# A change to a kernel

A Trainium2 kernel in Tile. Each change is traced through the code before it is run; then its result is given, and at the end why.

## The inputs

From the reference program:

~~~python
kernel_name = 'mk_conv_attn_hybrid_d2_conv_nhwc96_b0d37e'
~~~

The reference program's inputs, by name, type and shape:

~~~text
x: float32 [4, 64, 64, 96]
L0_conv_ln_gamma: float32 [96]
L0_conv_ln_beta: float32 [96]
L0_conv_W_in: float32 [96, 4896]
L0_conv_b_in: float32 [4896]
L0_conv_W_out: float32 [96, 96]
L0_conv_b_out: float32 [96]
L1_attn_Wqkv: float32 [96, 288]
L1_attn_bqkv: float32 [288]
L1_attn_Wff: float32 [96, 96]
L1_attn_bff: float32 [96]
L1_ffn_W1: float32 [384, 96]
L1_ffn_b1: float32 [384]
L1_ffn_W2: float32 [96, 384]
L1_ffn_b2: float32 [96]
~~~

## The kernel

This version passes the check below.

~~~python
from contextlib import ExitStack
import concourse.bass as bass
import concourse.tile as tile
from concourse import mybir
from concourse.masks import make_identity
from concourse._compat import with_exitstack
F32 = mybir.dt.float32
F32R = mybir.dt.float32r
F16 = mybir.dt.float16
F8 = mybir.dt.float8e5
AF = mybir.ActivationFunctionType
ALU = mybir.AluOpType
AX = mybir.AxisListType
P = 128
B, H, W, C = 4, 64, 64, 96
L = H * W
S = 16
CA = C + 1
J = 4
TC = P * J
NCH = L // TC
N = B * NCH
NCG = C // 32
NSH = S // 4
NT = NCG * NSH
G = 32
GR = C // G
HEADS = 6
D = C // HEADS
HID = 4 * C
NK = HID // P
A0, B0, C0 = 3 * C, 3 * C + C * S, 3 * C + 2 * C * S
FRONT = -22
GN0, GN_EVERY = 22, 6
FFN0 = 15
XBUFS = 2 * NCH + 5
DRAIN_EVERY = 2
@with_exitstack
def conv_attn_hybrid_kernel(
    ctx: ExitStack,
    tc: tile.TileContext,
    x: bass.AP,
    ln_gamma: bass.AP,
    ln_beta: bass.AP,
    w_in: bass.AP,
    b_in: bass.AP,
    w_out: bass.AP,
    b_out: bass.AP,
    wqkv: bass.AP,
    bqkv: bass.AP,
    wff: bass.AP,
    bff: bass.AP,
    w1: bass.AP,
    b1: bass.AP,
    w2: bass.AP,
    b2: bass.AP,
    out: bass.AP,
):
    nc = tc.nc
    PSUM = bass.MemoryType.PSUM
    ctx.enter_context(tc.manual_schedule())
    const = ctx.enter_context(tc.tile_pool(name="const", bufs=1))
    big = ctx.enter_context(tc.tile_pool(name="big", bufs=2))
    work = ctx.enter_context(tc.tile_pool(name="work", bufs=2))
    small = ctx.enter_context(tc.tile_pool(name="small", bufs=4))
    psum = ctx.enter_context(tc.tile_pool(name="psum", bufs=1, space=PSUM))
    BANKS = {"A": 2, "B": 1, "C": 1, "Y": 1, "M": 2, "G": 1}
    def bank(tag, shape, name):
        return psum.tile(shape, F32, tag=tag, name=name, bufs=BANKS[tag])
    x_v = x.rearrange("b h w c -> b (h w c)").rearrange(
        "b (i j p c) -> b i p j c", i=NCH, p=P, j=J
    )
    out_v = out.rearrange("b h w c -> b (h w c)").rearrange(
        "b (i j p c) -> b i p j c", i=NCH, p=P, j=J
    )
    xt = {}
    def load_x(b, i):
        t = big.tile([P, J, C], F32, tag="x", name=f"x_{b}_{i}", bufs=XBUFS)
        nc.sync.dma_start(t, x_v[b, i])
        xt[b, i] = t
    for i in range(NCH):
        load_x(0, i)
    gam = const.tile([C, 1], F32, name="gam")
    nc.scalar.dma_start(gam, ln_gamma.unsqueeze(1))
    bet = const.tile([C, 1], F32, name="bet")
    nc.scalar.dma_start(bet, ln_beta.unsqueeze(1))
    raw0 = big.tile([C, A0], F32, tag="x", name="raw0", bufs=XBUFS)
    nc.scalar.dma_start(raw0, w_in[:, 0:A0])
    raws, brows = {}, {}
    for k, c0 in enumerate((B0, A0, C0)):
        for cg in range(NCG):
            t = big.tile([C, 32 * S], F32, tag="xat", name=f"raw{k}{cg}", bufs=NCH + 2)
            n0 = c0 + cg * 32 * S
            nc.scalar.dma_start(t, w_in[:, n0 : n0 + 32 * S])
            raws[k, cg] = t
        brows[k] = work.tile([NCG, 32 * S], F32, tag="ch", name=f"brow{k}", bufs=6)
        nc.scalar.dma_start(
            brows[k], b_in[c0 : c0 + C * S].rearrange("(g n) -> g n", g=NCG)
        )
    b_dug = const.tile([C, 3], F32, name="b_dug")
    for k in range(3):
        nc.scalar.dma_start(b_dug[:, k : k + 1], b_in[k * C : (k + 1) * C].unsqueeze(1))
    ident = const.tile([P, P], F32, name="ident")
    make_identity(nc, ident)
    ones = const.tile([P, P], F32, name="ones")
    nc.gpsimd.memset(ones, 1.0)
    def blocks(name, heads, width, value):
        t = const.tile([C, heads, width], F32, name=name)
        nc.gpsimd.memset(t, value)
        nc.gpsimd.affine_select(
            out=t, in_=t, compare_op=ALU.is_ge, fill=0.0, base=0,
            pattern=[[-width, heads], [0, width]], channel_multiplier=1,
        )
        nc.gpsimd.affine_select(
            out=t, in_=t, compare_op=ALU.is_ge, fill=0.0, base=width - 1,
            pattern=[[width, heads], [0, width]], channel_multiplier=-1,
        )
        return t.rearrange("p h d -> p (h d)")
    third = blocks("third", G, GR, 1.0 / GR)
    mhalf = const.tile([P, J], F32, name="mhalf")
    nc.gpsimd.memset(mhalf, -0.5)
    def split_high(dst, src):
        nc.scalar.copy(dst[0:C, 0], src)
    def split_low(dst, src, engine):
        engine.tensor_tensor(dst[0:C, 1], src, dst[0:C, 0].bitcast(F32), ALU.subtract)
    def split_copies(dst):
        v = dst.bitcast(F32)
        nc.sync.dma_start(v[C:P, 0], v[64:C, 0])
        nc.sync.dma_start(v[C:P, 1], v[64:C, 1])
        nc.sync.dma_start(v[0:64, 2], v[0:64, 0])
        nc.sync.dma_start(v[64:P, 2], v[0:64, 1])
    def split_rows(xs, xl, lo):
        nc.sync.dma_start(xl[0:64, :].bitcast(F32), lo[0:64, :].bitcast(F32))
        nc.sync.dma_start(xl[64:P, :].bitcast(F32), lo[0:64, :].bitcast(F32))
        nc.sync.dma_start(xs[C:P, :].bitcast(F32), lo[64:C, :].bitcast(F32))
    def project(ps, wt, split):
        xs, xl = split
        for n, mv in enumerate((xs, xs, xl)):
            nc.tensor.matmul(ps, lhsT=wt[:, n], rhs=mv, start=(n == 0), stop=(n == 2))
    bets = const.tile([P, 2], F32R, name="bets")
    betl = const.tile([P, 2], F32R, name="betl")
    betlo = const.tile([C, 2], F32R, name="betlo")
    nc.scalar.copy(bets[0:C, :], bet.to_broadcast([C, 2]))
    nc.gpsimd.tensor_tensor(
        betlo, bet.to_broadcast([C, 2]), bets[0:C, :].bitcast(F32), ALU.subtract
    )
    split_rows(bets, betl, betlo)
    w_dug = const.tile([P, 3, 3 * C], F32R, name="w_dug")
    split_high(w_dug, raw0)
    split_low(w_dug, raw0, nc.gpsimd)
    split_copies(w_dug)
    w_bac = [const.tile([P, 3, NCG, NSH * P], F32R, name=f"w_{k}") for k in range(3)]
    b_bac = const.tile([P, 3, NCG, NSH], F32, name="b_bac")
    def cols(k, cg):
        return (
            w_bac[k][:, :, cg].rearrange("k n (s c) -> k n s c", s=S),
            raws[k, cg].rearrange("k (c s) -> k s c", s=S),
        )
    def high(k):
        for cg in range(NCG):
            split_high(*cols(k, cg))
    def low(k, engine):
        for cg in range(NCG):
            split_low(*cols(k, cg), engine)
        split_copies(w_bac[k].rearrange("k n g c -> k n (g c)"))
    def bias_dug():
        ps = bank("Y", [C, 3, 2], "dug_ps")
        for k in range(3):
            project(ps[:, k], w_dug[:, :, k * C : (k + 1) * C], (bets, betl))
        nc.vector.tensor_tensor(b_dug, b_dug, ps[:, :, 0], ALU.add)
    betd = []
    for nm, t in (("s", bets), ("l", betl)):
        m = const.tile([P, NCG, 4], F32R, name=f"betd_{nm}")
        nc.gpsimd.memset(m.bitcast(F32), 0.0)
        for cg in range(NCG):
            nc.gpsimd.tensor_copy(m[:, cg, cg : cg + 1], t[:, 0:1].bitcast(F32))
        betd.append(m)
    def bias(k):
        ps = bank("Y", [4, NSH * P], f"bias_ps{k}")
        for cg in range(NCG):
            for n, t in enumerate((betd[0], betd[0], betd[1])):
                nc.tensor.matmul(
                    ps, lhsT=t[:, cg, :], rhs=w_bac[k][:, n, cg],
                    start=(cg == 0 and n == 0), stop=(cg == NCG - 1 and n == 2),
                )
        row = work.tile([NCG, NSH * P], F32, tag="ch", name=f"bias{k}", bufs=6)
        nc.vector.tensor_tensor(
            row.rearrange("g (s c) -> g s c", s=S),
            ps[0:NCG].rearrange("g (s c) -> g s c", s=S),
            brows[k].rearrange("g (c s) -> g s c", s=S), ALU.add,
        )
        t_ps = bank("C", [P, NSH, NCG], f"biast_ps{k}")
        for sh in range(NSH):
            nc.tensor.transpose(
                t_ps[:, sh, :], row[:, sh * P : (sh + 1) * P], ident[:NCG, :NCG]
            )
        nc.vector.tensor_copy(b_bac[:, k], t_ps.rearrange("p h g -> p g h"))
    w_o = const.tile([CA, C], F32, name="w_o")
    nc.scalar.dma_start(w_o[0:C, :], w_out)
    nc.scalar.dma_start(w_o[C:CA, :], b_out.unsqueeze(0))
    w_qkv = const.tile([CA, 3 * C], F32, name="w_qkv")
    nc.scalar.dma_start(w_qkv[0:C, :], wqkv)
    nc.scalar.dma_start(w_qkv[C:CA, :], bqkv.unsqueeze(0))
    w_ff = const.tile([C, C], F32, name="w_ff")
    nc.scalar.dma_start(w_ff, wff)
    w_qt = const.tile([CA, CA], F32, name="w_qt")
    kvff = const.tile([CA, C], F32, name="kvff")
    nc.scalar.dma_start(kvff[C:CA, :], bff.unsqueeze(0))
    w1_q = const.tile([C, HID], F8, name="w1_q")
    w2_q = const.tile([P, NK, C], F8, name="w2_q")
    b1_q = const.tile([P, NK], F32, name="b1_q")
    b2_q = const.tile([P, C], F32, name="b2_q")
    w1_sb = big.tile([P, NK, C], F32, tag="x", name="w1_sb", bufs=XBUFS)
    nc.scalar.dma_start(w1_sb, w1.rearrange("(m p) k -> p m k", p=P))
    w2_sb = big.tile([C, HID], F32, tag="x", name="w2_sb", bufs=XBUFS)
    nc.scalar.dma_start(w2_sb, w2)
    b1_sb = big.tile([NK, P], F32, tag="x", name="b1_sb", bufs=XBUFS)
    nc.scalar.dma_start(b1_sb, b1.rearrange("(m p) -> m p", p=P))
    b2_sb = big.tile([P, C], F32, tag="x", name="b2_sb", bufs=XBUFS)
    nc.scalar.dma_start(b2_sb, b2.partition_broadcast(P))
    def weights_attention():
        nc.gpsimd.memset(w_qt[C:CA, :], 0.0)
        nc.gpsimd.memset(w_qt[C:CA, C:CA], 1.0)
        ps = bank("Y", [C, CA], "wq_ps")
        nc.tensor.transpose(ps, w_qkv[:, 0:C], ident[:CA, :CA])
        nc.vector.tensor_copy(w_qt[0:C, :], ps)
    def weights_ffn1():
        ps = bank("Y", [C, HID], "w1_ps")
        for m in range(NK):
            nc.tensor.transpose(ps[:, m * P : (m + 1) * P], w1_sb[:, m, :], ident)
        nc.vector.tensor_copy(w1_q, ps, saturate=False)
    def weights_ffn2():
        ps = bank("Y", [P, NK, C], "w2_ps")
        for m in range(NK):
            nc.tensor.transpose(ps[:, m, :], w2_sb[:, m * P : (m + 1) * P], ident[:C, :C])
        nc.vector.tensor_copy(w2_q, ps, saturate=False)
    def weights_bias():
        ps = bank("Y", [P, NK], "b1_ps")
        nc.tensor.transpose(ps, b1_sb, ident[:NK, :NK])
        b1_8 = small.tile([P, NK], F8, tag="b1_8", name="b1_8", bufs=1)
        nc.vector.tensor_copy(b1_8, ps, saturate=False)
        nc.vector.tensor_copy(b1_q, b1_8)
        b2_8 = small.tile([P, C], F8, tag="b2_8", name="b2_8", bufs=1)
        nc.vector.tensor_copy(b2_8, b2_sb, saturate=False)
        nc.vector.tensor_copy(b2_q, b2_8)
    yg = const.tile([CA, TC], F32, name="yg")
    nc.gpsimd.memset(yg[C:CA, :], 1.0)
    xa_t = []
    for r in range(2):
        t = const.tile([P, J, CA], F32, tag=f"xa{r}", name=f"xa{r}")
        nc.gpsimd.memset(t[:, :, C:CA], 1.0)
        xa_t.append(t)
    fold = const.tile([P, 32], F32, name="fold")
    hmask = []
    def late_constants():
        nc.gpsimd.tensor_tensor(fold, ident[:, 0:32], ident[:, 32:64], ALU.add)
        nc.gpsimd.tensor_tensor(fold, fold, ident[:, 64:96], ALU.add)
        nc.gpsimd.tensor_tensor(fold, fold, ident[:, 96:128], ALU.add)
        hmask.append(blocks("hmask", HEADS, D, D ** -0.5))
    gram_ps = bank("G", [CA, CA], "gram")
    nc.vector.memset(gram_ps, 0.0)
    def rsqrt(dst, var, eps):
        nc.gpsimd.tensor_scalar(dst, var, eps, None, ALU.add)
        nc.gpsimd.tensor_tensor(dst, dst, mhalf[:, : dst.shape[1]], ALU.pow)
    class LayerNorm:
        def __init__(self, eps, nm):
            self.eps, self.nm = eps, nm
        def stats(self, src):
            st = small.tile([P, J, 6], F32, tag="st", name=f"st_{self.nm}")
            self.mv = small.tile([P, J, 2], F32, tag="mv", name=f"mv_{self.nm}")
            for j in range(J):
                nc.vector.bn_stats(st[:, j, :], src[:, j, :])
            for j in range(J):
                nc.vector.bn_aggr(self.mv[:, j, :], st[:, j, :])
        def rstd(self):
            self.r = small.tile([P, J], F32, tag="rstd", name=f"rstd_{self.nm}")
            rsqrt(self.r, self.mv[:, :, 1], self.eps)
        def apply(self, dst, src):
            nmr = small.tile([P, J], F32, tag="nmr", name=f"nmr_{self.nm}")
            nc.vector.scalar_tensor_tensor(
                nmr, self.mv[:, :, 0], -1.0, self.r, ALU.mult, ALU.mult
            )
            for j in range(J):
                nc.scalar.activation(
                    dst[:, j, 0:C], src[:, j, :], AF.Identity,
                    bias=nmr[:, j : j + 1], scale=self.r[:, j : j + 1],
                )
        def apply_vector(self, dst, src):
            for j in range(J):
                nc.vector.tensor_scalar(
                    dst[:, j, 0:C], src[:, j, :], self.mv[:, j, 0:1], self.r[:, j : j + 1],
                    ALU.subtract, ALU.mult,
                )
    gn = {}
    def flat(t):
        return t.rearrange("p j c -> p (j c)")
    steps = {}
    def at(step, fn, *args):
        steps.setdefault(step, []).append((fn, args))
    class GroupNorm:
        def __init__(self, b):
            self.b = b
            self.mv = small.tile([C, 2], F32, tag="gmv", name=f"gmv_{b}", bufs=2)
        def transpose(self, n, tag):
            self.ps = bank(tag, [C, TC], f"gx_ps_{self.b}_{n}")
            for j in range(J):
                nc.tensor.transpose(
                    self.ps[:, j * P : (j + 1) * P], xt[self.b, n][:, j, :], ident
                )
        def stats(self, n):
            if n == 0:
                self.st = small.tile([C, NCH, 6], F32, tag="gst", name="gst_0", bufs=1)
            nc.vector.bn_stats(self.st[:, n, :], self.ps)
        def aggregate(self):
            nc.vector.bn_aggr(self.mv, self.st)
        def first(self):
            self.transpose(0, "B")
            t = small.tile([C, 1], F32, tag="gc", name=f"gc_{self.b}", bufs=2)
            nc.scalar.activation(self.ps, self.ps, AF.Copy, accum_out=t)
            self.c = small.tile([C, 1], F32, tag="gmc", name=f"gmc_{self.b}", bufs=2)
            nc.scalar.activation(self.c, t, AF.Copy, scale=-1.0 / TC)
            self.s = small.tile([C, 2, NCH], F32, tag="gsq", name=f"gsq_{self.b}", bufs=2)
        def sums(self, n):
            self.transpose(n, "B")
            for k, fn in enumerate((AF.Identity, AF.Square)):
                nc.scalar.activation(
                    self.ps, self.ps, fn, bias=self.c if k == 0 else 0.0,
                    accum_out=self.s[:, k, n : n + 1],
                )
        def moments(self):
            t = small.tile([C, 2], F32, tag="gt", name=f"gt_{self.b}", bufs=2)
            nc.vector.tensor_reduce(t, self.s, AX.X, ALU.add)
            nc.vector.tensor_scalar_mul(t, t, 1.0 / L)
            nc.vector.tensor_tensor(self.mv[:, 0:1], t[:, 0:1], self.c, ALU.subtract)
            nc.vector.tensor_tensor(t[:, 0:1], t[:, 0:1], t[:, 0:1], ALU.mult)
            nc.vector.tensor_tensor(self.mv[:, 1:2], t[:, 1:2], t[:, 0:1], ALU.subtract)
        def mean(self):
            ps = bank("M", [C, 2], f"gm_ps_{self.b}")
            nc.tensor.matmul(ps[:, 0:1], lhsT=third, rhs=self.mv[:, 0:1], start=True, stop=True)
            self.m = small.tile([C, 2], F32, tag="gm", name=f"gm_{self.b}", bufs=2)
            nc.vector.tensor_copy(self.m[:, 0:1], ps[:, 0:1])
            w = small.tile([C, 1], F32, tag="gw", name=f"gw_{self.b}", bufs=2)
            nc.vector.tensor_tensor(w, self.mv[:, 0:1], self.m[:, 0:1], ALU.subtract)
            nc.vector.scalar_tensor_tensor(
                w, w, w, self.mv[:, 1:2], ALU.mult, ALU.add
            )
            self.w = w
        def root(self):
            ps = bank("M", [C, 2], f"gv_ps_{self.b}")
            nc.tensor.matmul(ps[:, 0:1], lhsT=third, rhs=self.w, start=True, stop=True)
            v = small.tile([C, 1], F32, tag="gv", name=f"gv_{self.b}", bufs=2)
            nc.vector.tensor_scalar(v, ps[:, 0:1], 1e-5, None, ALU.add)
            nc.gpsimd.tensor_tensor(self.m[:, 1:2], v, mhalf[0:C, 0:1], ALU.pow)
        def diagonal(self):
            self.dg = small.tile([C, 2, C], F32, tag="gdg", name=f"gdg_{self.b}", bufs=1)
            for k in range(2):
                nc.scalar.activation(
                    self.dg[:, k, :], ident[0:C, 0:C], AF.Copy, scale=self.m[:, k : k + 1]
                )
        def spread(self):
            ps = bank("M", [P, 2, C], f"gmr_ps_{self.b}")
            nc.tensor.matmul(
                ps.rearrange("p k c -> p (k c)"), lhsT=ones[0:C, :],
                rhs=self.dg.rearrange("p k c -> p (k c)"), start=True, stop=True,
            )
            t = small.tile([P, 2, C], F32, tag="gmr", name=f"gmr_{self.b}", bufs=2)
            nc.scalar.copy(t, ps)
            gn[self.b] = [t[:, k, :].unsqueeze(1).to_broadcast([P, J, C]) for k in range(2)]
    def gn_first():
        q = GroupNorm(0)
        for n in range(NCH):
            q.transpose(n, "AM"[n % 2])
            q.stats(n)
        q.aggregate()
        q.mean()
        q.root()
        q.diagonal()
        q.spread()
    def group_norm(b, s0):
        q = {}
        def make():
            q["g"] = GroupNorm(b)
            q["g"].first()
        def call(name, *args):
            getattr(q["g"], name)(*args)
        at(s0 + GN0 - 6, make)
        for n in range(NCH):
            at(s0 + GN0 + GN_EVERY * n - 8, load_x, b, n)
            at(s0 + GN0 + GN_EVERY * n, call, "sums", n)
        e = s0 + GN0 + GN_EVERY * (NCH - 1) + 1
        for n, name in enumerate(("moments", "mean", "root", "diagonal", "spread")):
            at(e + n, call, name)
    split, rep, gate = {}, {}, {}
    def front(b, i, s0):
        nm = f"{b}_{i}"
        v, ln = {}, LayerNorm(1e-3, f"c_{nm}")
        def centre():
            v["t"] = big.tile([P, J, C], F32, tag="z", name=f"z_{nm}")
            nc.gpsimd.tensor_tensor(v["t"], xt[b, i], gn[b][0], ALU.subtract)
        def scale():
            nc.gpsimd.tensor_tensor(v["t"], v["t"], gn[b][1], ALU.mult)
        def transpose():
            v["ps"] = bank("M", [C, TC], f"xnt_ps_{nm}")
            for j in range(J):
                nc.tensor.transpose(v["ps"][:, j * P : (j + 1) * P], v["t"][:, j, :], ident)
        def high():
            v["xs"] = work.tile([P, TC], F32R, tag="xs", name=f"xs_{nm}")
            nc.scalar.activation(v["xs"][0:C, :], v["ps"], AF.Copy, scale=gam)
        def low():
            lo = work.tile([C, TC], F32R, tag="lo", name=f"lo_{nm}", bufs=1)
            v["xl"] = work.tile([P, TC], F32R, tag="xl", name=f"xl_{nm}")
            nc.vector.scalar_tensor_tensor(
                lo, v["ps"], gam, v["xs"][0:C, :].bitcast(F32), ALU.mult, ALU.subtract
            )
            split_rows(v["xs"], v["xl"], lo)
            split[b, i] = v["xs"], v["xl"]
        def copies(tag, src):
            for cg in range(NCG):
                t = work.tile([P, TC], F32, tag=tag, name=f"{tag}_{nm}_{cg}", bufs=5)
                for q in range(4):
                    nc.sync.dma_start(t[q * 32 : (q + 1) * 32, :], src[cg * 32 : (cg + 1) * 32, :])
                rep[tag, b, i, cg] = t
        def proj(k):
            ps = v["ps"] = bank("M", [C, TC], f"dug{k}_ps_{nm}")
            project(ps, w_dug[:, :, k * C : (k + 1) * C], split[b, i])
        def d_out():
            v["d"] = work.tile([C, TC], F32, tag="d", name=f"d_{nm}", bufs=1)
            nc.scalar.activation(v["d"], v["ps"], AF.Identity, bias=b_dug[:, 2:3])
            copies("d4", v["d"])
        def du_out():
            du = work.tile([C, TC], F32, tag="du", name=f"du_{nm}", bufs=1)
            nc.vector.scalar_tensor_tensor(
                du, v["ps"], b_dug[:, 0:1], v["d"], ALU.add, ALU.mult
            )
            copies("du4", du)
        def gate_out():
            gate[b, i] = work.tile([C, TC], F32, tag="gate", name=f"gate_{nm}")
            nc.scalar.activation(gate[b, i], v["ps"], AF.Sigmoid, bias=b_dug[:, 1:2])
        s = s0 + FRONT
        at(s, centre)
        at(s + 1, scale)
        at(s + 5, lambda: ln.stats(v["t"]))
        at(s + 6, ln.rstd)
        at(s + 7, lambda: ln.apply(v["t"], v["t"]))
        at(s + 10, transpose)
        at(s + 11, high)
        at(s + 11, low)
        at(s + 14, proj, 2)
        at(s + 15, d_out)
        at(s + 15, proj, 0)
        at(s + 16, du_out)
        at(s + 16, proj, 1)
        at(s + 17, gate_out)
    state = {}
    class Tile:
        def __init__(self, k):
            self.g, r = divmod(k, NT)
            self.sh, self.cg = divmod(r, NCG)
            self.b, self.i = divmod(self.g, NCH)
            self.nm = f"{self.b}_{self.i}_{self.sh}_{self.cg}"
            self.cols = slice(self.sh * P, (self.sh + 1) * P)
        def proj(self, tag, wt):
            ps = bank(tag, [P, TC], f"{tag}ps_{self.nm}")
            project(ps, wt[:, :, self.cg, self.cols], split[self.b, self.i])
            return ps
        def bias(self, k):
            return b_bac[:, k, self.cg, self.sh : self.sh + 1]
        def b_proj(self):
            self.b_ps = self.proj("B", w_bac[0])
        def b_copy(self):
            self.bu = work.tile([P, TC], F32, tag="bu", name=f"bu_{self.nm}", bufs=4)
            nc.scalar.activation(self.bu, self.b_ps, AF.Identity, bias=self.bias(0))
        def b_mul(self):
            nc.gpsimd.tensor_tensor(
                self.bu, self.bu, rep["du4", self.b, self.i, self.cg], ALU.mult
            )
        def a_proj(self):
            self.a_ps = self.proj("A", w_bac[1])
        def a_mul(self):
            nc.vector.scalar_tensor_tensor(
                self.a_ps, self.a_ps, self.bias(1), rep["d4", self.b, self.i, self.cg],
                ALU.add, ALU.mult,
            )
        def scan(self):
            self.h = work.tile([P, TC], F32, tag="h", name=f"h_{self.nm}", bufs=3)
            nc.vector.tensor_tensor_scan(
                self.h, self.a_ps, self.bu,
                0.0 if self.i == 0 else state[self.sh, self.cg], ALU.mult, ALU.add,
            )
        def keep(self):
            if self.i < NCH - 1:
                st = small.tile(
                    [P, 1], F32, tag=f"state{self.sh}{self.cg}", name=f"state_{self.nm}", bufs=2
                )
                nc.scalar.copy(st, self.h[:, TC - 1 : TC])
                state[self.sh, self.cg] = st
        def c_proj(self):
            self.c_ps = self.proj("C", w_bac[2])
        def c_mul(self):
            self.ch = work.tile([P, TC], F32, tag="ch", name=f"ch_{self.nm}", bufs=6)
            nc.vector.scalar_tensor_tensor(
                self.ch, self.c_ps, self.bias(2), self.h, ALU.add, ALU.mult
            )
    tiles = {}
    y_ps = {}
    def state_sum(b, i, sh):
        g = b * NCH + i
        if sh == 0:
            y_ps[g] = bank("Y", [C, TC], f"y_ps_{b}_{i}")
        for cg in range(NCG):
            nc.tensor.matmul(
                y_ps[g][cg * 32 : (cg + 1) * 32, :], lhsT=fold,
                rhs=tiles.pop(g * NT + NCG * sh + cg).ch,
                start=(sh == 0), stop=(sh == NSH - 1),
                tile_position=(0, 32 * cg), skip_group_check=True,
            )
    xat = {}
    def tail(b, i, s0):
        nm = f"{b}_{i}"
        v, ln = {}, LayerNorm(1e-5, f"a_{nm}")
        t, xa = xt[b, i], xa_t[i % 2]
        def gated():
            nc.vector.tensor_tensor(
                yg[0:C, :], y_ps.pop(b * NCH + i), gate.pop((b, i)), ALU.mult
            )
        def project_out():
            ps = v["ps"] = bank("M", [P, J, C], f"o_ps_{nm}")
            for j in range(J):
                nc.tensor.matmul(
                    ps[:, j, :], lhsT=yg[:, j * P : (j + 1) * P], rhs=w_o, start=True, stop=True
                )
        def residual():
            nc.vector.tensor_tensor(t, v["ps"], t, ALU.add)
        def gram():
            ps = v["ps"] = bank("M", [CA, J, P], f"xat_ps_{nm}")
            for j in range(J):
                nc.tensor.transpose(ps[:, j, :], xa[:, j, :], ident)
            for j in range(J):
                nc.tensor.matmul(
                    gram_ps, lhsT=xa[:, j, :], rhs=xa[:, j, :], start=False,
                    stop=(i == NCH - 1 and j == J - 1), skip_group_check=True,
                )
        def keep():
            xat[b, i] = big.tile([CA, J, P], F32, tag="xat", name=f"xat_{nm}", bufs=NCH + 2)
            nc.scalar.copy(xat[b, i], v["ps"])
        at(s0 + 1, gated)
        at(s0 + 2, project_out)
        at(s0 + 3, residual)
        at(s0 + 4, lambda: ln.stats(t))
        at(s0 + 5, ln.rstd)
        at(s0 + 6, lambda: ln.apply(xa, t))
        at(s0 + 7, gram)
        at(s0 + 8, keep)
    rmat = {}
    def attn_matrix(b, s0):
        v = {}
        def gram_out():
            v["g"] = work.tile([CA, CA], F32, tag="g_sb", name=f"g_sb_{b}", bufs=1)
            nc.vector.tensor_copy(v["g"], gram_ps)
            nc.vector.memset(gram_ps, 0.0)
        def mm(shape, nm, lhsT, rhs):
            v["ps"] = bank("M", shape, f"{nm}_ps_{b}")
            nc.tensor.matmul(v["ps"], lhsT=lhsT, rhs=rhs, start=True, stop=True)
        def gk():
            mm([CA, C], "gk", v["g"], w_qkv[:, C : 2 * C])
            v["gk"] = work.tile([CA, C], F32, tag="gk", name=f"gk_{b}", bufs=1)
            nc.vector.tensor_copy(v["gk"], v["ps"])
        def kv():
            mm([C, C], "kv", w_qkv[:, 2 * C : 3 * C], v["gk"])
            v["kv"] = work.tile([C, C], F32, tag="kv", name=f"kv_{b}", bufs=1)
            nc.vector.tensor_tensor(
                v["kv"], v["ps"], hmask[0], ALU.mult
            )
        def ff():
            mm([C, C], "f", v["kv"], w_ff)
            nc.vector.tensor_copy(kvff[0:C, :], v["ps"])
        def r():
            mm([CA, C], "r", w_qt, kvff)
            rmat[b] = work.tile([CA, C], F32, tag="rmat", name=f"rmat_{b}")
            nc.vector.tensor_copy(rmat[b], v["ps"])
        for n, fn in enumerate((gram_out, gk, kv, ff, r)):
            at(s0 + 8 + n, fn)
    def ffn(b, i, s0, drain):
        nm = f"{b}_{i}"
        v, ln = {}, LayerNorm(1e-5, f"f_{nm}")
        t = xt[b, i]
        def attention():
            ps = v["ps"] = bank("A" if drain else "M", [P, J, C], f"a_ps_{nm}")
            xa = xat.pop((b, i))
            for j in range(J):
                nc.tensor.matmul(
                    ps[:, j, :], lhsT=xa[:, j, :], rhs=rmat[b], start=True, stop=True
                )
        def residual():
            nc.vector.tensor_tensor(t, v["ps"], t, ALU.add)
        def apply():
            v["xn"] = work.tile([P, J, C], F32, tag="xn2", name=f"xn2_{nm}", bufs=1)
            (ln.apply_vector if drain else ln.apply)(v["xn"], t)
        def transpose():
            ps = bank("B" if drain else "M", [C, TC], f"xq_ps_{nm}")
            for j in range(J):
                nc.tensor.transpose(ps[:, j * P : (j + 1) * P], v["xn"][:, j, :], ident)
            v["xq"] = work.tile([C, TC], F8, tag="xq", name=f"xq_{nm}")
            nc.scalar.activation(v["xq"], ps, AF.Copy, saturate=False)
        def hidden(m):
            v["h", m] = bank(("C", "Y", "M")[m] if drain else "M", [P, TC], f"h_ps{m}_{nm}")
            nc.tensor.matmul(
                v["h", m], lhsT=w1_q[:, m * P : (m + 1) * P], rhs=v["xq"], start=True, stop=True
            )
        def relu(m):
            if m == 0:
                v["hq"] = work.tile([P, NK, TC], F8, tag="hq", name=f"hq_{nm}", bufs=1)
            h16 = work.tile([P, TC], F16, tag="h16", name=f"h16_{m}_{nm}")
            nc.scalar.copy(h16, v["h", m])
            hr = work.tile([P, TC], F16, tag="hr", name=f"hr_{m}_{nm}")
            bias = b1_q[:, m : m + 1]
            if drain:
                nc.vector.tensor_scalar(hr, h16, bias, 0.0, ALU.add, ALU.max)
            else:
                nc.scalar.activation(hr, h16, AF.Relu, bias=bias)
            v["hr", m] = hr
        def quant(m):
            nc.scalar.activation(v["hq"][:, m, :], v["hr", m], AF.Copy, saturate=False)
        def project_out():
            ps = v["ps"] = bank("M", [P, J, C], f"y2_ps_{nm}")
            for j in range(J):
                for m in range(NK):
                    nc.tensor.matmul(
                        ps[:, j, :], lhsT=v["hq"][:, m, j * P : (j + 1) * P], rhs=w2_q[:, m, :],
                        start=(m == 0), stop=(m == NK - 1),
                    )
        def round_out():
            v["y16"] = work.tile([P, J, C], F16, tag="y16", name=f"y16_{nm}", bufs=1)
            nc.scalar.copy(v["y16"], v["ps"])
        def bias_out():
            v["yb"] = work.tile([P, J, C], F16, tag="yb", name=f"yb_{nm}", bufs=1)
            nc.gpsimd.tensor_tensor(
                v["yb"], v["y16"], b2_q.unsqueeze(1).to_broadcast([P, J, C]), ALU.add
            )
        def store():
            o = work.tile([P, J, C], F32, tag="o", name=f"o_{nm}", bufs=1)
            nc.gpsimd.tensor_tensor(o, t, v["yb"], ALU.add)
            nc.sync.dma_start(out_v[b, i], o)
        at(s0, attention)
        at(s0 + 1, residual)
        at(s0 + 2, lambda: ln.stats(t))
        at(s0 + 3, ln.rstd)
        at(s0 + 4, apply)
        at(s0 + 5, transpose)
        for m in range(NK):
            at(s0 + 6 + m, hidden, m)
            at(s0 + 7 + m, relu, m)
            at(s0 + 7 + m + drain, quant, m)
        at(s0 + 10 + drain, project_out)
        at(s0 + 11 + drain, round_out)
        at(s0 + 12 + drain, bias_out)
        at(s0 + 13 + drain, store)
    high(0)
    low(0, nc.gpsimd)
    gn_first()
    high(1)
    low(1, nc.vector)
    high(2)
    at(FRONT, bias_dug)
    at(FRONT + 5, bias, 0)
    at(FRONT + 6, low, 2, nc.vector)
    at(FRONT + 10, bias, 1)
    at(FRONT + 14, bias, 2)
    at(FRONT + 10, late_constants)
    for n, fn in enumerate((weights_attention, weights_ffn1, weights_ffn2, weights_bias)):
        at(FRONT + 15 + n, fn)
    K = N * NT
    for b in range(B):
        for i in range(NCH):
            s0 = (b * NCH + i) * NT
            front(b, i, s0)
            for sh in range(NSH):
                at(s0 + NCG * (sh + 1), state_sum, b, i, sh)
            at(s0 + NT, tail, b, i, s0 + NT)
            if b < B - 1:
                at(s0 + NCH * NT + FFN0, ffn, b, i, s0 + NCH * NT + FFN0, False)
            else:
                e = K + FFN0 + DRAIN_EVERY * i
                at(e, ffn, b, i, e, True)
        if b + 1 < B:
            group_norm(b + 1, b * NCH * NT)
        at((b + 1) * NCH * NT, attn_matrix, b, (b + 1) * NCH * NT)
    def call(step):
        todo = steps.get(step, [])
        n = 0
        while n < len(todo):
            fn, args = todo[n]
            fn(*args)
            n += 1
    s = FRONT
    while s < K or any(q >= s for q in steps):
        for k in (s, s + 1, s + 2):
            if 0 <= k < K and k not in tiles:
                tiles[k] = Tile(k)
        if 0 <= s + 1 < K:
            tiles[s + 1].a_proj()
        if 0 <= s < K:
            tiles[s].c_proj()
        if 0 < s <= K:
            last.keep()
        if 0 <= s + 1 < K:
            tiles[s + 1].b_mul()
        if 0 <= s < K:
            last = tiles[s]
            last.scan()
        if 0 <= s + 1 < K:
            tiles[s + 1].a_mul()
        if 0 <= s < K:
            last.c_mul()
        call(s)
        if 0 <= s + 2 < K:
            tiles[s + 2].b_proj()
            tiles[s + 2].b_copy()
        s += 1
_INS = [
    "x", "L0_conv_ln_gamma", "L0_conv_ln_beta", "L0_conv_W_in", "L0_conv_b_in", "L0_conv_W_out",
    "L0_conv_b_out", "L1_attn_Wqkv", "L1_attn_bqkv", "L1_attn_Wff", "L1_attn_bff", "L1_ffn_W1",
    "L1_ffn_b1", "L1_ffn_W2", "L1_ffn_b2",
]
_OUTS = [((B, H, W, C), "float32")]
def kernel(**inputs):
    import numpy as _np
    import concourse.bacc as _bacc
    import concourse.tile as _tile
    from concourse import mybir as _mybir
    from concourse.bass_utils import run_bass_kernel_spmd as _run
    nc = _bacc.Bacc("TRN2", target_bir_lowering=False, num_devices=1)
    arrays, args = {}, []
    for name in _INS:
        a = _np.ascontiguousarray(inputs[name])
        arrays[f"in_{name}_dram"] = a
        args.append(nc.dram_tensor(f"in_{name}_dram", a.shape, _mybir.dt.from_np(a.dtype), kind="ExternalInput").ap())
    for i, (shape, dtype) in enumerate(_OUTS):
        dt = _mybir.dt.from_np(_np.dtype(dtype))
        args.append(nc.dram_tensor(f"out_{i}_dram", shape, dt, kind="ExternalOutput").ap())
    with _tile.TileContext(nc) as tc:
        conv_attn_hybrid_kernel(tc, *args)
    r = _run(nc, [arrays], core_ids=[0])
    got = tuple(r.results[0][f"out_{i}_dram"] for i in range(len(_OUTS)))
    return got[0]
~~~

## The check

Each version is built for the chip and then run in the instruction-level simulator with its race detector on. The run must end, and the outputs must be finite and agree with the reference within bounds. A version can fail by a data race, a semaphore race, a deadlock, NaN or inf, wrong values, a read of memory that it has not written, or a refusal by the build. The simulator fills memory that was never written with NaN and refuses most reads of bytes that still belong to an earlier tile. Tile gives a tile its slot at its first write; tiles of one tag take their slots in the order in which the code first writes them, while other ready work may be reordered; a deadlock over slots is found when the kernel is built. The race detector takes semaphore waits and drains, with what follows from them, as order. Queue order serves between TensorE's matmuls and transposes, except in the row-tile case below; on another engine it does not order a compute instruction's write after an earlier compute instruction's read, whatever the distance. It also counts as data races, when nothing orders them, two engines on one PSUM bank and 32-partition quadrant, reads included; two matmuls from different row tiles of one tiling mode into one bank and quadrant; and two Pool instructions in which different Q7 cores both read or both write the same 16 partitions, the cores being counted from each operand's start partition. A wait on an engine's compute instruction covers its earlier compute instructions. Most reads of SBUF or PSUM bytes last written under another tensor's name are refused, padding included.

## Change 1, to the kernel above

~~~diff
--- before.py
+++ after.py
@@ -31,9 +31,9 @@
 NK = HID // P
 A0, B0, C0 = 3 * C, 3 * C + C * S, 3 * C + 2 * C * S
 FRONT = -22
-GN0, GN_EVERY = 22, 6
-FFN0 = 15
-XBUFS = 2 * NCH + 5
+GN0, GN_EVERY = 24, 6
+FFN0 = 26
+XBUFS = 2 * NCH + 6
 DRAIN_EVERY = 2
 @with_exitstack
 def conv_attn_hybrid_kernel(
@@ -93,7 +93,7 @@
             n0 = c0 + cg * 32 * S
             nc.scalar.dma_start(t, w_in[:, n0 : n0 + 32 * S])
             raws[k, cg] = t
-        brows[k] = work.tile([NCG, 32 * S], F32, tag="ch", name=f"brow{k}", bufs=6)
+        brows[k] = work.tile([NCG, 32 * S], F32, tag="ch", name=f"brow{k}", bufs=8)
         nc.scalar.dma_start(
             brows[k], b_in[c0 : c0 + C * S].rearrange("(g n) -> g n", g=NCG)
         )
@@ -183,7 +183,7 @@
                     ps, lhsT=t[:, cg, :], rhs=w_bac[k][:, n, cg],
                     start=(cg == 0 and n == 0), stop=(cg == NCG - 1 and n == 2),
                 )
-        row = work.tile([NCG, NSH * P], F32, tag="ch", name=f"bias{k}", bufs=6)
+        row = work.tile([NCG, NSH * P], F32, tag="ch", name=f"bias{k}", bufs=8)
         nc.vector.tensor_tensor(
             row.rearrange("g (s c) -> g s c", s=S),
             ps[0:NCG].rearrange("g (s c) -> g s c", s=S),
@@ -352,7 +352,7 @@
             nc.vector.tensor_scalar(v, ps[:, 0:1], 1e-5, None, ALU.add)
             nc.gpsimd.tensor_tensor(self.m[:, 1:2], v, mhalf[0:C, 0:1], ALU.pow)
         def diagonal(self):
-            self.dg = small.tile([C, 2, C], F32, tag="gdg", name=f"gdg_{self.b}", bufs=1)
+            self.dg = work.tile([C, 2, C], F32, tag="o", name=f"gdg_{self.b}", bufs=1)
             for k in range(2):
                 nc.scalar.activation(
                     self.dg[:, k, :], ident[0:C, 0:C], AF.Copy, scale=self.m[:, k : k + 1]
@@ -383,9 +383,9 @@
             q["g"].first()
         def call(name, *args):
             getattr(q["g"], name)(*args)
-        at(s0 + GN0 - 6, make)
+        at(s0 + GN0 - 1, make)
         for n in range(NCH):
-            at(s0 + GN0 + GN_EVERY * n - 8, load_x, b, n)
+            at(s0 + GN0 + GN_EVERY * n - 3, load_x, b, n)
             at(s0 + GN0 + GN_EVERY * n, call, "sums", n)
         e = s0 + GN0 + GN_EVERY * (NCH - 1) + 1
         for n, name in enumerate(("moments", "mean", "root", "diagonal", "spread")):
@@ -468,7 +468,7 @@
         def b_proj(self):
             self.b_ps = self.proj("B", w_bac[0])
         def b_copy(self):
-            self.bu = work.tile([P, TC], F32, tag="bu", name=f"bu_{self.nm}", bufs=4)
+            self.bu = work.tile([P, TC], F32, tag="bu", name=f"bu_{self.nm}", bufs=5)
             nc.scalar.activation(self.bu, self.b_ps, AF.Identity, bias=self.bias(0))
         def b_mul(self):
             nc.gpsimd.tensor_tensor(
@@ -482,7 +482,7 @@
                 ALU.add, ALU.mult,
             )
         def scan(self):
-            self.h = work.tile([P, TC], F32, tag="h", name=f"h_{self.nm}", bufs=3)
+            self.h = work.tile([P, TC], F32, tag="h", name=f"h_{self.nm}", bufs=2)
             nc.vector.tensor_tensor_scan(
                 self.h, self.a_ps, self.bu,
                 0.0 if self.i == 0 else state[self.sh, self.cg], ALU.mult, ALU.add,
@@ -497,12 +497,16 @@
         def c_proj(self):
             self.c_ps = self.proj("C", w_bac[2])
         def c_mul(self):
-            self.ch = work.tile([P, TC], F32, tag="ch", name=f"ch_{self.nm}", bufs=6)
+            self.ch = work.tile([P, TC], F32, tag="ch", name=f"ch_{self.nm}", bufs=8)
             nc.vector.scalar_tensor_tensor(
                 self.ch, self.c_ps, self.bias(2), self.h, ALU.add, ALU.mult
             )
     tiles = {}
     y_ps = {}
+    def pair_sum(k):
+        t = tiles.pop(k).ch
+        s = tiles[k - NCG].ch
+        nc.gpsimd.tensor_tensor(s, s, t, ALU.add)
     def state_sum(b, i, sh):
         g = b * NCH + i
         if sh == 0:
@@ -511,7 +515,7 @@
             nc.tensor.matmul(
                 y_ps[g][cg * 32 : (cg + 1) * 32, :], lhsT=fold,
                 rhs=tiles.pop(g * NT + NCG * sh + cg).ch,
-                start=(sh == 0), stop=(sh == NSH - 1),
+                start=(sh == 0), stop=(sh == NSH - 2),
                 tile_position=(0, 32 * cg), skip_group_check=True,
             )
     xat = {}
@@ -549,8 +553,8 @@
         at(s0 + 4, lambda: ln.stats(t))
         at(s0 + 5, ln.rstd)
         at(s0 + 6, lambda: ln.apply(xa, t))
-        at(s0 + 7, gram)
-        at(s0 + 8, keep)
+        at(s0 + 8, gram)
+        at(s0 + 9, keep)
     rmat = {}
     def attn_matrix(b, s0):
         v = {}
@@ -579,7 +583,7 @@
             rmat[b] = work.tile([CA, C], F32, tag="rmat", name=f"rmat_{b}")
             nc.vector.tensor_copy(rmat[b], v["ps"])
         for n, fn in enumerate((gram_out, gk, kv, ff, r)):
-            at(s0 + 8 + n, fn)
+            at(s0 + 10 + n, fn)
     def ffn(b, i, s0, drain):
         nm = f"{b}_{i}"
         v, ln = {}, LayerNorm(1e-5, f"f_{nm}")
@@ -597,22 +601,22 @@
             v["xn"] = work.tile([P, J, C], F32, tag="xn2", name=f"xn2_{nm}", bufs=1)
             (ln.apply_vector if drain else ln.apply)(v["xn"], t)
         def transpose():
-            ps = bank("B" if drain else "M", [C, TC], f"xq_ps_{nm}")
+            ps = bank("C" if drain else "M", [C, TC], f"xq_ps_{nm}")
             for j in range(J):
                 nc.tensor.transpose(ps[:, j * P : (j + 1) * P], v["xn"][:, j, :], ident)
             v["xq"] = work.tile([C, TC], F8, tag="xq", name=f"xq_{nm}")
             nc.scalar.activation(v["xq"], ps, AF.Copy, saturate=False)
         def hidden(m):
-            v["h", m] = bank(("C", "Y", "M")[m] if drain else "M", [P, TC], f"h_ps{m}_{nm}")
+            v["h", m] = bank("BYC"[m] if drain else "M", [P, TC], f"h_ps{m}_{nm}")
             nc.tensor.matmul(
                 v["h", m], lhsT=w1_q[:, m * P : (m + 1) * P], rhs=v["xq"], start=True, stop=True
             )
         def relu(m):
             if m == 0:
                 v["hq"] = work.tile([P, NK, TC], F8, tag="hq", name=f"hq_{nm}", bufs=1)
-            h16 = work.tile([P, TC], F16, tag="h16", name=f"h16_{m}_{nm}")
+            h16 = work.tile([P, TC], F16, tag="h16", name=f"h16_{m}_{nm}", bufs=1)
             nc.scalar.copy(h16, v["h", m])
-            hr = work.tile([P, TC], F16, tag="hr", name=f"hr_{m}_{nm}")
+            hr = work.tile([P, TC], F16, tag="hr", name=f"hr_{m}_{nm}", bufs=1)
             bias = b1_q[:, m : m + 1]
             if drain:
                 nc.vector.tensor_scalar(hr, h16, bias, 0.0, ALU.add, ALU.max)
@@ -622,7 +626,7 @@
         def quant(m):
             nc.scalar.activation(v["hq"][:, m, :], v["hr", m], AF.Copy, saturate=False)
         def project_out():
-            ps = v["ps"] = bank("M", [P, J, C], f"y2_ps_{nm}")
+            ps = v["ps"] = bank("A" if drain else "M", [P, J, C], f"y2_ps_{nm}")
             for j in range(J):
                 for m in range(NK):
                     nc.tensor.matmul(
@@ -646,15 +650,15 @@
         at(s0 + 2, lambda: ln.stats(t))
         at(s0 + 3, ln.rstd)
         at(s0 + 4, apply)
-        at(s0 + 5, transpose)
-        for m in range(NK):
-            at(s0 + 6 + m, hidden, m)
-            at(s0 + 7 + m, relu, m)
-            at(s0 + 7 + m + drain, quant, m)
-        at(s0 + 10 + drain, project_out)
-        at(s0 + 11 + drain, round_out)
-        at(s0 + 12 + drain, bias_out)
-        at(s0 + 13 + drain, store)
+        at(s0 + 6, transpose)
+        for m, d in enumerate((8, 9, 11)):
+            at(s0 + d, hidden, m)
+            at(s0 + d + 1, relu, m)
+            at(s0 + d + 1, quant, m)
+        at(s0 + (14 if drain else 17), project_out)
+        at(s0 + (15 if drain else 18), round_out)
+        at(s0 + (16 if drain else 19), bias_out)
+        at(s0 + (17 if drain else 20), store)
     high(0)
     low(0, nc.gpsimd)
     gn_first()
@@ -674,13 +678,15 @@
         for i in range(NCH):
             s0 = (b * NCH + i) * NT
             front(b, i, s0)
-            for sh in range(NSH):
-                at(s0 + NCG * (sh + 1), state_sum, b, i, sh)
-            at(s0 + NT, tail, b, i, s0 + NT)
+            for sh in range(0, NSH, 2):
+                for cg in range(NCG):
+                    at(s0 + NCG * (sh + 1) + cg + 1, pair_sum, s0 + NCG * (sh + 1) + cg)
+                at(s0 + NCG * (sh + 2) + 1, state_sum, b, i, sh)
+            at(s0 + NT, tail, b, i, s0 + NT + 1)
             if b < B - 1:
                 at(s0 + NCH * NT + FFN0, ffn, b, i, s0 + NCH * NT + FFN0, False)
             else:
-                e = K + FFN0 + DRAIN_EVERY * i
+                e = K + 16 + DRAIN_EVERY * i
                 at(e, ffn, b, i, e, True)
         if b + 1 < B:
             group_norm(b + 1, b * NCH * NT)
@@ -693,9 +699,11 @@
             fn(*args)
             n += 1
     s = FRONT
+    made = set()
     while s < K or any(q >= s for q in steps):
-        for k in (s, s + 1, s + 2):
-            if 0 <= k < K and k not in tiles:
+        for k in (s, s + 1, s + 2, s + 3):
+            if 0 <= k < K and k not in made:
+                made.add(k)
                 tiles[k] = Tile(k)
         if 0 <= s + 1 < K:
             tiles[s + 1].a_proj()
@@ -703,8 +711,8 @@
             tiles[s].c_proj()
         if 0 < s <= K:
             last.keep()
-        if 0 <= s + 1 < K:
-            tiles[s + 1].b_mul()
+        if 0 <= s + 2 < K:
+            tiles[s + 2].b_mul()
         if 0 <= s < K:
             last = tiles[s]
             last.scan()
@@ -713,9 +721,9 @@
         if 0 <= s < K:
             last.c_mul()
         call(s)
-        if 0 <= s + 2 < K:
-            tiles[s + 2].b_proj()
-            tiles[s + 2].b_copy()
+        if 0 <= s + 3 < K:
+            tiles[s + 3].b_proj()
+            tiles[s + 3].b_copy()
         s += 1
 _INS = [
     "x", "L0_conv_ln_gamma", "L0_conv_ln_beta", "L0_conv_W_in", "L0_conv_b_in", "L0_conv_W_out",
~~~

### Trace

1. Diff, in order.
   - Constants: GN0=24, FFN0=26, XBUFS=22.
   - `ch` tag 6 to 8 slots at all three sites.
   - `gdg` moves from pool `small` to `work` tag `o` (1 slot).
   - Group norm `make` and `load_x` steps move.
   - `bu` 4 to 5, `h` 3 to 2.
   - New `pair_sum` on GpSimd; `state_sum` stops at sh==2.
   - `gram`/`keep` one step later, `attn_matrix` two later.
   - Drain banks: transpose C, hidden B/Y/C, project_out A.
   - `h16` and `hr` 2 to 1 slot.
   - FFN steps become 6, hidden 8/9/11, relu and quant 9/10/12, project_out 14 or 17.
   - Main loop: `pair_sum` calls, tail one later, drain base K+16, `made` set, b_proj and b_copy at s+3, b_mul at s+2.

2. Sizes: L=4096, NCH=8, NT=12, K=384. Growth per partition: x +1536, ch +4096, bu +2048, h -2048, gdg -768, h16 -1024, hr -1024, so +2816 bytes. With tiles rounded to 32 bytes: const 70176, big 33792+20480+3072=57344, work 80800, small 3968. The sum is 212288. The Trainium skill's SBUF page leaves about 208 KiB = 212992 usable. It fits by a few hundred bytes.

3. Is the x tag short of slots? `load_x` for batch 2 runs at 117+6n; `ffn(0,i)` stores at 96+12i+26+20 = 142+12i. At n=6 (step 153), 8+8+7=23 minus one released gives 22. At n=7 (step 159), 24 minus two (142, 154) gives 22. XBUFS=22, so it closes, with the weight staging tiles released long before.

4. Group norm: make at 23, first load at 21, sums 24..66, moments to spread 67..71. `centre` of chunk (1,0) is at 96-22=74, so `gn[1]` exists. `gdg` at step 70, 166 or 262 shares slot `o` with stores 12 steps apart from 142 on. At 166, and likewise at 262, both fall in one step, but each is consumed by work that needs nothing from the other. It closes.

5. `xat`: kept at 22+12j, popped at 122+12i. At j=9 (step 130), ten made and one popped leaves 9 of 10. Gram for (0,7) is at 105, `gram_out` at 106, the next gram at 117. `r` at 110 precedes the first attention at 122. It closes.

6. `pair_sum`: k=3,4,5 at steps 4,5,6 add into tiles 0,1,2; `state_sum(sh=0)` at 7 pops 0,1,2. k=9,10,11 at 10,11,12 add into 6,7,8, popped at 13 with sh=2, which is `stop=(sh == NSH - 2)`. All twelve tiles count once. The operands are SBUF tiles on 128 equal partitions, so each Q7 core keeps its own 16 and GpSimd has no PSUM operand. `gated` is at s0+14, and the next Y tile is first written at s0+19. It closes.

7. Lookahead: `b_proj` of tile 0 at s=-3 reads `split[0,0]` from step -11, and `b_copy` reads `b_bac` from -17. `b_mul` at s=-2 reads `du4` from -6. `made` keeps tile 5, popped at 6, from being rebuilt. For `h` with 2 slots, `keep` of s-1 and `c_mul` of s-1 are both emitted before `scan` of s+1, which reuses that slot. It closes.

8. FFN in the steady state: chunks are 12 steps apart. hq is first written at +9 and last read at +17; the next chunk's first write is at +21. The three hr tiles follow one another: relu writes hr_m, quant reads it, and the slot is free. No cycle here.

9. FFN at the boundary with the drain. `ffn(2,7)` starts at 276+96+26=398. `ffn(3,0)` starts at `e = K + 16 + DRAIN_EVERY * i` = 400.
   - (2,7): relu and quant 0 at 407, 1 at 408, 2 at 410; project_out at 415.
   - (3,0): relu and quant 0 at 409, 1 at 410, 2 at 412; project_out at 414.

   Here chunk (3,0)'s m=0 falls before chunk (2,7)'s m=2. Does the slot order allow that?

10. Slots: `hq` has bufs=1, held by (2,7) from quant 0 at 407 until its last reader, `project_out`. `hr` now has bufs=1, and its first writes in code order are (2,7) m=0, m=1, then (3,0) m=0 at 409, then (2,7) m=2 at 410.
   - hr_0 of (3,0) takes the only hr slot once hr_1 of (2,7) has been read. It is released only after quant 0 of (3,0).
   - quant 0 of (3,0) is the first write of hq (3,0), which needs the hq slot of (2,7).
   - That slot is released by project_out of (2,7), whose m=2 matmuls read `v["hq"][:, 2, ...]`, written by quant 2 of (2,7).
   - quant 2 reads hr_2 of (2,7), whose first write needs the hr slot held by hr_0 of (3,0).

   The cycle is closed.

11. Can reordering open it? First writes within one tag keep code order, so hr_2 of (2,7) cannot overtake hr_0 of (3,0). If the ScalarE queue is kept in code order, quant 0 of (3,0) at 409 also sits ahead of quant 2 of (2,7) at 410 and blocks it directly. Both readings deadlock.

12. Does the pattern recur? Consecutive drain chunks are 2 steps apart. The next chunk's m=0 is at e+11 and the earlier chunk's m=2 is at e+12, so the same cycle holds between (3,0) and (3,1). In the version before, quant ran at 8, 9, 10 after e, and the next chunk's quant 0 at e+10 was registered after the earlier quant 2. Its `ffn(2,7)` began at 387 and projected at 397, before the drain's first quant at 407. The new offset (8, 9, 11) breaks that order.

13. Drain banks: the transpose uses C, then hidden m=2 uses C at +11, with the next chunk's transpose at +8. Each is read by a ScalarE copy soon after. Attention and project_out rotate through the two A slots. No fault is needed from these places.

14. Weighing: the space, the x slots and the pair sums close. The hr/hq cycle is certain on every schedule that keeps a tag's write order, and it is found when the kernel is built, before any value is computed. The forecast is a deadlock over slots, first between `ffn(2,7)` and `ffn(3,0)`.

Verdict before the run: it deadlocks (chance of passing: 5 in 100).

### Result

The version deadlocked.

~~~text
DeadlockException: Deadlock detected!
Tile hq_3_0_15279 (needed by I-15284, InstActivation from kernel.py::627) is waiting for a slot of tag 'hq' of pool 'work' (bufs=1); all of that tag's slots are held by hq_2_7_15231.
Tile h_ps2_3_0_15330 (needed by I-15331, InstMatmult from kernel.py::611) is waiting for a slot of tag 'C' of pool 'psum' (bufs=1); all of that tag's slots are held by xq_ps_3_2_15303.
If the tiles on a line above must be live at the same time, raise bufs= for their tag or give some of them another tag.
  line 749, in kernel: with _tile.TileContext(nc) as tc:
~~~

## Trying a fix

Steps 9, 10 and 12 found this fault. The message's `hq_3_0` waits for the one slot held by `hq_2_7`; with that ScalarE queue stuck, `xq_ps_3_2` keeps bank `C` from `h_ps2_3_0`. Both drain offsets need widening, since three `hq` tiles would not fit.

~~~diff
--- before.py
+++ after.py
@@ -35,5 +35,5 @@
 FFN0 = 26
 XBUFS = 2 * NCH + 6
-DRAIN_EVERY = 2
+DRAIN_EVERY = 3
 @with_exitstack
 def conv_attn_hybrid_kernel(
@@ -687,5 +687,5 @@
                 at(s0 + NCH * NT + FFN0, ffn, b, i, s0 + NCH * NT + FFN0, False)
             else:
-                e = K + 16 + DRAIN_EVERY * i
+                e = K + 22 + DRAIN_EVERY * i
                 at(e, ffn, b, i, e, True)
         if b + 1 < B:
~~~

Chunk (3,0) now quantises at 415, after `project_out` of (2,7) is registered. Between drain chunks, quant 2 and the next quant 0 share e+12 in that order; before `project_out` at e+14, TensorE needs nothing queued behind quant 0. Bank `C` alternates likewise. No bytes are added. The remaining risk is a race or slot fault elsewhere in the large change, hidden by the build's refusal; the recount of the drain itself closes. Chance of passing: 82 in 100.

The patched version passed the check.

The run confirms that the wider spacing orders every drain tag; it was not run on a chip. The patch cures the fault and gives up part of the overlap between chunks. "with that ScalarE queue stuck" tells only part of what keeps bank `C`: it would also be kept by a cycle of its own. "need widening" is too strong: drain `hq` could use idle `ch` slots, though that alone leaves the `C` cycle. Neither hunk was tested alone.

## Why change 1 failed

The `hq` wait is as the trace found it. The second fault is a separate cycle, which would stand with `hq` cured.

`xq` has two slots. With chunks two steps apart, the transpose of (3,2) takes bank C at 410, and its ScalarE copy writes the third drain `xq` tile. The slot it needs is held by `xq_3_0`, whose last reader is hidden 2 at 411. That matmul wants bank C.

The rule: a slot passes on only after its tile's last use, and a tag's first writes keep code order.

At three steps apart that `xq` write falls at e+12, after hidden 2 at e+11, so the wider spacing cures this cycle too.

Before the change, `ffn(2,7)` projected at 397, ahead of the first drain quant. `hidden(2)` at e+8 preceded the `xq` write two chunks later at e+9, and used M while the transpose used B.

On a chip. The build stops while the instructions are being ordered, so no program exists and nothing reaches a chip.

The trace in hindsight. The forecast before the first run was right. Steps 9 and 10 decided it; the message does not list `hr`, and step 10's link follows from the code.

Step 13 is false: "Each is read by a ScalarE copy soon after". The read of `xq_ps_3_2` waits for an `xq` slot. Step 13 compared only the next transpose at +8, not the one at +10, and missed the message's second line.

Step 7 is false: "`made` keeps tile 5, popped at 6, from being rebuilt". From step 6 the range starts at 6 or later, so tile 5 could not be rebuilt anyway.

The patched version passes with one `hr` slot, one `hq` slot and two `xq` slots, so step order alone is enough to open both cycles.

To carry over. When step offsets, start steps or slot counts change where two overlapping stages share a tag, list the tag's first writes and last reads across the boundary. Include the chunk two ahead, and follow each wait through every other tag and bank it touches.
